# A change to a kernel

A Trainium2 kernel in raw Bass. Each change is traced through the code before it is run; then its result is given, and at the end why.

## The inputs

From the reference program:

~~~python
kernel_name = 'mk_sandwich_d1_jaxref_r4_2120cc'
_drawn_inputs = setup_inputs
def setup_inputs(seed: int=0):
    np.random.seed(seed)
    _w = jnp.asarray
    def _L0_attn_setup():
        import jax, jax.numpy as jnp
        import numpy as np
        DIM = 512
        HIDDEN = 1024
        BATCH = 4
        SEQ = 512
        key = jax.random.key(seed)
        ks = jax.random.split(key, 4)
        scale_in = 1.0 / np.sqrt(DIM)
        scale_out = 1.0 / np.sqrt(HIDDEN)
        return {'x': jax.random.normal(ks[0], (BATCH, SEQ, DIM), dtype=jnp.float32), 'W_in': jax.random.normal(ks[1], (HIDDEN, DIM), dtype=jnp.float32) * scale_in, 'b_in': jnp.zeros((HIDDEN,), dtype=jnp.float32), 'W_out': jax.random.normal(ks[2], (DIM, HIDDEN), dtype=jnp.float32) * scale_out, 'b_out': jnp.zeros((DIM,), dtype=jnp.float32), 'gamma': jnp.ones((HIDDEN,), dtype=jnp.float32), 'beta': jnp.zeros((HIDDEN,), dtype=jnp.float32)}
    _L0_attn_in = _L0_attn_setup()
    def _L0_ffn_setup():
        import jax, jax.numpy as jnp
        import numpy as np
        B, S, H, I = (1, 64, 512, 1536)
        def _quantized_matmul(x, w, scale):
            wq = w.astype(jnp.float8_e4m3fn).astype(x.dtype)
            y = jnp.einsum('bsi,io->bso', x, wq)
            return y * scale
        key = jax.random.key(seed)
        ks = jax.random.split(key, 7)
        return {'x': jax.random.normal(ks[0], (B, S, H), dtype=jnp.float32), 'gate_w': jax.random.normal(ks[1], (H, I), dtype=jnp.float32) * 0.02, 'up_w': jax.random.normal(ks[2], (H, I), dtype=jnp.float32) * 0.02, 'down_w': jax.random.normal(ks[3], (I, H), dtype=jnp.float32) * 0.02, 'gate_scale': jax.random.uniform(ks[4], (I,), dtype=jnp.float32, minval=0.5, maxval=1.5), 'up_scale': jax.random.uniform(ks[5], (I,), dtype=jnp.float32, minval=0.5, maxval=1.5), 'down_scale': jax.random.uniform(ks[6], (H,), dtype=jnp.float32, minval=0.5, maxval=1.5)}
    _L0_ffn_in = _L0_ffn_setup()
    _d = {'L0_attn_x': _L0_attn_in['x'], 'L0_attn_W_in': _L0_attn_in['W_in'], 'L0_attn_b_in': _L0_attn_in['b_in'], 'L0_attn_W_out': _L0_attn_in['W_out'], 'L0_attn_b_out': _L0_attn_in['b_out'], 'L0_attn_gamma': _L0_attn_in['gamma'], 'L0_attn_beta': _L0_attn_in['beta'], 'L0_ffn_gate_w': _L0_ffn_in['gate_w'], 'L0_ffn_up_w': _L0_ffn_in['up_w'], 'L0_ffn_down_w': _L0_ffn_in['down_w'], 'L0_ffn_gate_scale': _L0_ffn_in['gate_scale'], 'L0_ffn_up_scale': _L0_ffn_in['up_scale'], 'L0_ffn_down_scale': _L0_ffn_in['down_scale']}
    _x0 = _d['L0_attn_x']
    _d['L0_attn_x'] = jax.random.normal(jax.random.fold_in(jax.random.key(seed), 1), (2, 1024, 512), dtype=_x0.dtype)
    del _x0
    return _d
def setup_inputs(seed=0):
    import zlib
    import numpy as np
    out = dict(_drawn_inputs(seed))
    spreads = {'L0_attn_b_in': (0.0, 0.1),
     'L0_attn_b_out': (0.0, 0.1),
     'L0_attn_gamma': (1.0, 0.2),
     'L0_attn_beta': (0.0, 0.1)}
    factors = {}
    for name, (base, spread) in spreads.items():
        noise = np.random.default_rng([zlib.crc32(name.encode()), seed]).standard_normal(out[name].shape)
        drawn = base * np.exp(spread * noise) if base else spread * noise
        out[name] = jnp.asarray(drawn.astype(out[name].dtype))
    for name, factor in factors.items():
        out[name] = (out[name] * factor).astype(out[name].dtype)
    return out
~~~

## The kernel

This version passes the check below. Parts that the changes do not touch are left out, as marked.

~~~python
from contextlib import ExitStack
import concourse.bass as bass
from concourse import mybir
P = 128
F32 = mybir.dt.float32
F32R = mybir.dt.float32r
I32 = mybir.dt.int32
ALU = mybir.AluOpType
ACT = mybir.ActivationFunctionType
AX_X = mybir.AxisListType.X
LN_EPS = 1e-5
EXPONENT_BITS = 0x7F800000
LEAST_NORMAL = 2.0 ** -6
ROUNDING_CONSTANT = 1.5 * 2.0 ** 20
E4M3FN_OVERFLOW = 464.0
HUGE = 1e38
class Queue:
    def __init__(self):
        self.items = {"sync": [], "tensor": [], "vector": [], "scalar": [], "gpsimd": []}
        self.added = 0
    def add(self, engine, slot, emit, rank=1):
        self.added += 1
        self.items[engine].append((slot, rank, self.added, emit))
    def emit(self, engine, eng, n):
        for _, _, _, emit in sorted(self.items[engine], key=lambda item: item[:3]):
            emit(eng, n)
        take_out(eng)
TAKEN = {}
def take(eng, sem, count=1):
    seen = TAKEN.get(sem.name, (0, sem))[0] + count
    TAKEN[sem.name] = (seen, sem)
    eng.wait_ge(sem, seen)
def take_out_one(eng):
    if TAKEN:
        seen, sem = TAKEN.pop(next(iter(TAKEN)))
        eng.sem_inc(sem, -seen)
def take_out(eng):
    while TAKEN:
        take_out_one(eng)
def pass_on(eng, sem):
    eng.sem_inc(sem, 1)
def recurrent_sandwich_kernel(nc, x, w_in_t, w_out_t, b_in, beta, gamma, b_out, gate_w, up_w, down_w,
                              gate_scale, up_scale, down_scale, identity, out):
    batch, seq, dim = x.shape
    hidden = w_in_t.shape[1]
    inner = gate_w.shape[1]
    KD = dim // P
    KH = hidden // P
    KI = inner // P
    T = 128
    NB = seq // T
    CH = KH * batch
    TOK = batch * T
    SLICES = 4
    TS = T // SLICES
    HALF = dim // 2
# ... lines 57 to 59 left out
    with ExitStack() as ctx:
        def sb(name, shape, dt=F32):
            return ctx.enter_context(nc.sbuf_tensor(name, shape, dt))
        def ps(name, shape):
            return ctx.enter_context(nc.psum_tensor(name, shape, F32))
        def sem(name):
            return ctx.enter_context(nc.semaphore(name))
        w_in_sb = sb("w_in_sb", [P, KD, hidden])
        w_out_sb = sb("w_out_sb", [P, KH, dim])
        gate_q = sb("gate_q", [P, KD, inner], F32R)
        up_q = sb("up_q", [P, KD, inner], F32R)
# ... lines 71 to 76 left out
        gate_scale_cols = sb("gate_scale_cols", [P, KI])
        up_scale_sb = sb("up_scale_sb", [P, KI])
# ... lines 79 to 81 left out
        RAW = 3
# ... lines 83 to 92 left out
        NP = len(pieces)
# ... lines 94 to 98 left out
        pairs = sb("pairs", [P, T, CH, 2])
        states = sb("states", [P, CH, T])
        x_res = sb("x_res", [P, batch, dim])
# ... lines 102 to 104 left out
        x1_hi = sb("x1_hi", [P, KD, TOK], F32R)
        x1_lo = sb("x1_lo", [P, KD, TOK], F32R)
        NF = 3
        sigm = sb("sigm", [P, NF, TOK])
        gated = sb("gated", [P, NF, TOK])
        fused = sb("fused", [P, NF, TOK])
        fused_hi = sb("fused_hi", [P, NF, TOK], F32R)
        fused_lo = sb("fused_lo", [P, NF, TOK], F32R)
# ... lines 113 to 119 left out
        NG = 3
        gate_up = [ps(f"gate_up{i}", [P, 2, TOK]) for i in range(NG)]
# ... lines 122 to 127 left out
        s_raw_free = [sem(f"s_raw_free{i}") for i in range(RAW)]
        s_piece_ready = sem("s_piece_ready")
        s_converted = {who: sem(f"s_converted_by_{who}") for who in ("gpsimd", "vector")}
        s_pool_self = sem("s_pool_self")
        s_self = {w: sem(f"s_self_{w}") for w in ("x", "y", "r", "z", "fused", "pieces", "rounding", "setup")}
# ... lines 133 to 135 left out
        s_guarded = sem("s_guarded")
# ... lines 137 to 154 left out
        s_wide_free = [sem(f"s_wide_free{i}") for i in range(4)]
        s_gate_up_free = [sem(f"s_gate_up_free{i}") for i in range(NG)]
        s_y_psum = sem("s_y_psum")
        s_x_res = sem("s_x_res")
        s_x_res_free = sem("s_x_res_free")
        s_y_norm = sem("s_y_norm")
        s_x1 = sem("s_x1")
        s_x1_norm = sem("s_x1_norm")
# ... lines 163 to 165 left out
        s_x1_split = sem("s_x1_split")
        s_x1_split_free = sem("s_x1_split_free")
        s_gate_up = sem("s_gate_up")
        s_sigm = sem("s_sigm")
        s_fused = sem("s_fused")
        s_fused_free = sem("s_fused_free")
        s_fused_split = sem("s_fused_split")
        s_fused_split_free = sem("s_fused_split_free")
        s_z_psum = sem("s_z_psum")
        s_z_norm = sem("s_z_norm")
        s_out_ready = sem("s_out_ready")
# ... lines 177 to 180 left out
                def halves(eng, n, half=half):
                    eng.bn_stats(stats[w][:, b, half, :], src[:, b, half * HALF:(half + 1) * HALF]).then_inc(
                        s_self[w], 1)
                q.add("vector", halves_at[half], halves)
            def aggregate(eng, n):
                take(eng, s_self[w], 2)
                eng.bn_aggr(mean_var[w][:, b, :], stats[w][:, b, :, :].rearrange("p h s -> p (h s)")).then_inc(
                    s_mv[w], 1)
            q.add("vector", whole_at, aggregate)
            def root(eng, n):
                take(eng, s_mv[w])
                eng.tensor_scalar(var_eps[w][:, b:b + 1], mean_var[w][:, b, 1:2], LN_EPS, 1.0, ALU.add,
                                  ALU.mult).then_inc(s_pool_self, 1)
                take(eng, s_pool_self)
                eng.tensor_tensor(rstd[w][:, b:b + 1], var_eps[w][:, b:b + 1], minus_half[:, 0:1],
                                  ALU.pow).then_inc(s_rstd[w], 1)
            q.add("gpsimd", whole_at, root)
        def ln_apply(eng, w, dst, src, b):
            take(eng, s_rstd[w])
            return eng.tensor_scalar(dst[:, b, :], src[:, b, :], mean_var[w][:, b, 0:1], rstd[w][:, b:b + 1],
                                     ALU.subtract, ALU.mult)
        def setup(q):
            def loads(eng, n):
                eng.dma_start(x_in[:, :, :], x_blocks[0]).then_inc(s_x_in, 16)
                eng.dma_start(ident[:, :], identity).then_inc(s_ident_in, 16)
                eng.dma_start(cols[:, 0, :], b_in).then_inc(s_small_in, 16)
                eng.dma_start(cols[:, 1, :], beta).then_inc(s_small_in, 16)
                eng.dma_start(cols[:, 2, :], gamma).then_inc(s_small_in, 16)
                eng.dma_start(gate_scale_cols[:, :], gate_scale).then_inc(s_const_in, 16)
                eng.dma_start(up_scale_sb[:, :], up_scale).then_inc(s_const_in, 16)
                eng.dma_start(w_in_sb[:, :, :], w_in_t.rearrange("(k p) h -> p k h", p=P)).then_inc(s_w_in_in, 16)
            q.add("sync", 0, loads)
            def late_loads(eng, n):
                eng.dma_start(b_out_rows[:, :], b_out.to_broadcast([P, dim])).then_inc(s_const_in, 16)
                eng.dma_start(down_scale_rows[:, :], down_scale.to_broadcast([P, dim])).then_inc(s_const_in, 16)
                eng.dma_start(w_out_sb[:, :, :], w_out_t.rearrange("(k p) d -> p k d", p=P)).then_inc(s_w_out_in, 16)
            q.add("sync", 1, late_loads)
            def first_vector(eng, n):
                eng.memset(warm[:, :], 0.0).then_inc(s_warm, 1)
                eng.memset(factors[:, :, :], 0.0).then_inc(s_self["setup"], 1)
                eng.memset(pairs[:, 0, :, :], 0.0).then_inc(s_self["setup"], 1)
                take(eng, s_self["setup"], 2)
                pass_on(eng, s_setup)
            q.add("vector", 0, first_vector)
            def first_pool(eng, n):
                eng.memset(minus_half[:, :], -0.5).then_inc(s_pool_self, 1)
                take(eng, s_pool_self)
                take(eng, s_setup)
            q.add("gpsimd", 0, first_pool)
            def small_vector(eng, n):
                take(eng, s_small_in, 48)
                eng.tensor_tensor(u_bias[:, :], cols[:, 0, :], cols[:, 1, :], ALU.add).then_inc(s_self["setup"], 1)
                for b in range(batch):
                    eng.tensor_copy(factors[:, b:CH:batch, 1], cols[:, 2, :]).then_inc(s_self["setup"], 1)
                take(eng, s_self["setup"], 1 + batch)
                pass_on(eng, s_scale_ready)
            q.add("vector", 3, small_vector)
            def warm_up(eng, n):
                take(eng, s_warm)
                eng.activation(warm[:, 0:1], warm[:, 1:2], ACT.Sigmoid)
                take(eng, s_scale_ready)
            q.add("scalar", 0, warm_up)
        def by_pool(i):
            return i % 3 != 2
        GATE_UP_PIECES = NP - KI
        LAST_POOL_GATE_UP = max(i for i in range(GATE_UP_PIECES) if by_pool(i))
        assert not by_pool(GATE_UP_PIECES - 1) and not by_pool(NP - 1)
        def convert(q, i, slot):
            src, dst = pieces[i]
            r = i % RAW
            on_pool = by_pool(i)
            def load(eng, n):
                take(eng, s_raw_free[r])
                eng.dma_start(raw[:, r, :], src).then_inc(s_raw_in[r], 16)
            q.add("sync", slot, load)
            def binade(eng, n):
                take(eng, s_raw_in[r], 16)
                eng.tensor_scalar(rounder[:, r, :].bitcast(I32), raw[:, r, :].bitcast(I32), EXPONENT_BITS, None,
                                  ALU.bitwise_and).then_inc(s_self["pieces"], 1)
            q.add("vector", slot, binade)
            def peak(eng, n):
                eng.tensor_reduce(peaks[:, i:i + 1], raw[:, r, :], AX_X, ALU.max,
                                  apply_absolute_value=True).then_inc(s_self["pieces"], 1)
            q.add("vector", slot + 1, peak)
            def constant(eng, n):
                take(eng, s_self["pieces"], 2)
                eng.tensor_scalar(rounder[:, r, :], rounder[:, r, :], LEAST_NORMAL, ROUNDING_CONSTANT, ALU.max,
                                  ALU.mult).then_inc(s_piece_ready if on_pool else s_self["rounding"], 1)
            q.add("vector", slot + 2, constant)
            def add_constant(eng, n):
                me = s_pool_self if on_pool else s_self["rounding"]
                take(eng, s_piece_ready if on_pool else s_self["rounding"])
                eng.tensor_tensor(raw[:, r, :], raw[:, r, :], rounder[:, r, :], ALU.add).then_inc(me, 1)
            def take_off(eng, n):
                me = s_pool_self if on_pool else s_self["rounding"]
                take(eng, me)
                eng.tensor_tensor(dst, raw[:, r, :], rounder[:, r, :], ALU.subtract).then_inc(me, 1)
            def report(eng, n):
                take(eng, s_pool_self if on_pool else s_self["rounding"])
                if i < NP - RAW:
                    pass_on(eng, s_raw_free[r])
                if i == LAST_POOL_GATE_UP or i >= GATE_UP_PIECES:
                    pass_on(eng, s_converted["gpsimd" if on_pool else "vector"])
            who = "gpsimd" if on_pool else "vector"
            q.add(who, slot + 3, add_constant)
            q.add(who, slot + (3 if on_pool else 4), take_off)
            q.add(who, slot + (3 if on_pool else 5), report)
        def guard_weights(q, slot, first, end, poisoned):
            def steps(eng, n):
                def step(ins):
                    ins.then_inc(s_self["setup"], 1)
                    take(eng, s_self["setup"])
                step(eng.tensor_reduce(guard[:, 0:1], peaks[:, first:end], AX_X, ALU.max))
                step(eng.tensor_scalar(guard[:, 1:2], guard[:, 0:1], E4M3FN_OVERFLOW, E4M3FN_OVERFLOW, ALU.max,
                                       ALU.subtract))
                step(eng.tensor_scalar(guard[:, 2:3], guard[:, 1:2], HUGE, HUGE, ALU.mult, ALU.mult))
                step(eng.tensor_scalar(guard[:, 3:4], guard[:, 2:3], 0.0, None, ALU.mult))
                step(eng.tensor_tensor(poisoned, poisoned.bitcast(F32), guard[:, 3:4], ALU.add))
                pass_on(eng, s_guarded)
            q.add("vector", slot, steps)
        def before(q, at, load_next, first=False):
            for b in range(batch):
                if b == 0:
                    def arrived(eng, n):
                        take(eng, s_x_in, 16)
# ... lines 306 to 308 left out
                def norm(eng, n, b=b):
                    ln_apply(eng, "x", x_in, x_in, b).then_inc(s_x_norm, 1)
                q.add("vector", at["x_norm"][b], norm)
            if load_next is not None:
                def load(eng, n):
                    take(eng, s_x_in_free)
                    if isinstance(n, int):
                        src = x_blocks[load_next(n)]
                    else:
                        src = x_blocks[bass.ds(load_next(n), 1)].rearrange("o t b d -> (o t) b d")
                    eng.dma_start(x_in[:, :, :], src).then_inc(s_x_in, 16)
                q.add("sync", at["t1_copy"][-1], load)
            for b in range(batch):
                bank = gate_up[b][:, :, :].rearrange("p v t -> p (v t)")
                def transposes(eng, n, b=b, bank=bank):
                    if first and b == 0:
                        take(eng, s_ident_in, 16)
                    take(eng, s_x_norm)
                    take(eng, s_gate_up_free[b])
                    for k in range(KD):
                        ins = eng.transpose(bank[:, k * P:(k + 1) * P], x_in[:, b, k * P:(k + 1) * P],
                                            ident[:, :])
                    ins.then_inc(s_t1, 1)
                q.add("tensor", at["t1"], transposes)
                for half in range(2):
                    def copy(eng, n, b=b, bank=bank, half=half):
                        if half == 0:
                            take(eng, s_t1)
                            if b == 0:
                                take(eng, s_x_norm_t_free)
                            if b == batch - 1:
                                pass_on(eng, s_x_in_free)
                        ks = slice(half * KD // 2, (half + 1) * KD // 2)
                        ins = eng.copy(x_norm_t[:, ks, b * P:(b + 1) * P],
                                       bank[:, half * HALF:(half + 1) * HALF].rearrange("p (k t) -> p k t", t=P))
                        if half == 1:
                            ins.then_inc(s_x_norm_t, 1)
                    q.add("scalar", at["t1_copy"][2 * b + half], copy)
            for m in range(KH // 2):
                bank = m % 2
                def project(eng, n, m=m, bank=bank):
# ... lines 350 to 356 left out
                    for jj in range(2):
                        j = 2 * m + jj
                        for k in range(KD):
                            ins = eng.matmul(wide[bank][:, jj * TOK:(jj + 1) * TOK],
                                             w_in_sb[:, k, j * P:(j + 1) * P], x_norm_t[:, k, :],
                                             start=(k == 0), stop=(k == KD - 1))
                    ins.then_inc(s_u_psum, 1)
                q.add("tensor", at["u"][m], project)
                for jj in range(2):
                    def add_bias(eng, n, m=m, bank=bank, jj=jj):
# ... lines 367 to 376 left out
                        if jj == 1:
                            ins.then_inc(s_wide_free[bank] if m < KH // 2 - 1 else s_u_rows, 1)
                    q.add("scalar", at["u_copy"][m] + jj, add_bias)
            def relay_u(eng, n):
                take(eng, s_u_rows)
                pass_on(eng, s_wide_free[(KH // 2 - 1) % 2])
            q.add("gpsimd", at["pairs"], relay_u)
        def place_u(q, slot, s):
            def place(eng, n):
                ts = slice(s * TS, (s + 1) * TS)
                ins = eng.tensor_scalar(pairs[:, ts, :, 1].rearrange("p t c -> p c t"), u_rows[:, :, ts], 0.0, 1.0,
                                          ALU.add, ALU.mult)
                if s < SLICES - 1:
                    ins.then_inc(s_pairs_u, 1)
                else:
                    ins.then_inc(s_pool_self, 1)
                    take(eng, s_pool_self)
                    pass_on(eng, s_pairs_u)
                    pass_on(eng, s_u_rows_free)
            q.add("gpsimd", slot, place)
        def recurrence(q):
            for t in range(T):
                def pre_activation(eng, n, t=t):
                    if t:
                        take(eng, s_state)
                    if t % TS == 0:
                        if t:
                            pass_on(eng, s_slice_done)
                        take(eng, s_pairs_u)
                    eng.tensor_tensor_scan(preact[:, t % 2, :, :].rearrange("p c k -> p (c k)"),
                                           factors[:, :, :].rearrange("p c k -> p (c k)"),
                                           pairs[:, t, :, :].rearrange("p c k -> p (c k)"), 0.0, ALU.mult,
                                           ALU.add).then_inc(s_preact, 1)
                    take_out_one(eng)
                q.add("vector", t, pre_activation, rank=-2)
                def state(eng, n, t=t):
                    if t % TS == 0:
                        take(eng, s_slice_copied)
                    take(eng, s_preact)
                    eng.activation(pairs[:, (t + 1) % T, :, 0], preact[:, t % 2, :, 1], ACT.Tanh).then_inc(s_state, 1)
                    take_out_one(eng)
                q.add("scalar", t, state, rank=-1)
            def end_vector(eng, n):
                take(eng, s_state)
                pass_on(eng, s_slice_done)
            q.add("vector", T, end_vector, rank=2)
        def copy_states(q, slot, s):
            def collect(eng, n):
                take(eng, s_slice_done)
                if s == 0:
                    take(eng, s_states_free)
                first, last = s * TS + 1, (s + 1) * TS + 1
                end = min(last, T)
                ins = eng.tensor_scalar(states[:, :, first - 1:end - 1],
                                        pairs[:, first:end, :, 0].rearrange("p t c -> p c t"), 0.0, 1.0, ALU.add,
                                        ALU.mult)
                if last > T:
                    ins = eng.tensor_scalar(states[:, :, T - 1:T],
                                            pairs[:, 0:1, :, 0].rearrange("p t c -> p c t"), 0.0, 1.0, ALU.add,
                                            ALU.mult)
                    ins.then_inc(s_pool_self, 1)
                    take(eng, s_pool_self)
                    pass_on(eng, s_states)
                    pass_on(eng, s_slice_copied)
                else:
                    ins.then_inc(s_slice_copied, 1)
            q.add("gpsimd", slot, collect)
        LAG = 2
        def down_chunk(q, i, slot, first=False):
            f = i % NF
            def products(eng, n):
                take(eng, s_fused_split)
                if first:
                    take(eng, s_converted["gpsimd" if by_pool(GATE_UP_PIECES + i) else "vector"])
                    if i == KI - 1:
                        take(eng, s_guarded)
                for b in range(batch):
                    if i == 0:
                        take(eng, s_wide_free[2 + b])
                    for part in (fused_hi, fused_lo):
                        ins = eng.matmul(wide[2 + b][:, :], part[:, f, b * P:(b + 1) * P], down_q[:, i, :],
                                         start=(i == 0 and part is fused_hi),
                                         stop=(i == KI - 1 and part is fused_lo))
                    if i == KI - 1:
                        ins.then_inc(s_z_psum, 1)
                if i < KI - 1:
                    ins.then_inc(s_fused_split_free, 1)
            q.add("tensor", slot, products)
        def after(q, at, first=False):
            def load_residual(eng, n):
                take(eng, s_x_res_free)
                if isinstance(n, int):
                    src = x_blocks[n - 1]
                else:
                    src = x_blocks[bass.ds(n - 1, 1)].rearrange("o t b d -> (o t) b d")
                eng.dma_start(x_res[:, :, :], src).then_inc(s_x_res, 16)
            q.add("sync", 0, load_residual)
            for b in range(batch):
                def project(eng, n, b=b):
                    if b == 0:
                        if first:
                            take(eng, s_w_out_in, 16)
                        take(eng, s_states)
                    take(eng, s_wide_free[b])
                    for j in range(KH):
                        ins = eng.matmul(wide[b][:, :], states[:, j * batch + b, :], w_out_sb[:, j, :],
                                         start=(j == 0), stop=(j == KH - 1))
                    ins.then_inc(s_y_psum, 1)
                q.add("tensor", at["y"][b], project)
                for half in range(2):
                    def add_bias(eng, n, b=b, half=half):
                        hs = slice(half * HALF, (half + 1) * HALF)
                        if half == 0:
                            take(eng, s_y_psum)
                            if b == batch - 1:
                                pass_on(eng, s_states_free)
                        eng.tensor_tensor(y[:, b, hs], wide[b][:, hs], b_out_rows[:, hs],
                                          ALU.add).then_inc(s_self["y"], 1)
                    q.add("vector", at["y_copy"][b] + half, add_bias)
                def free_bank(eng, n, b=b):
                    take(eng, s_self["y"], 2)
                    pass_on(eng, s_wide_free[b])
# ... lines 499 to 501 left out
                def norm(eng, n, b=b):
                    ln_apply(eng, "y", y, y, b).then_inc(s_y_norm, 1)
                q.add("vector", at["y_norm"][b], norm)
                def residual(eng, n, b=b):
                    take(eng, s_y_norm)
                    if b == 0:
                        take(eng, s_x_res, 16)
                    eng.tensor_tensor(x_res[:, b, :], y[:, b, :], x_res[:, b, :], ALU.add).then_inc(s_x1, 1)
                q.add("gpsimd", at["y_norm"][b], residual)
                def arrived(eng, n, b=b):
                    take(eng, s_x1)
# ... lines 513 to 515 left out
                def norm2(eng, n, b=b):
                    take(eng, s_x1_norm_free)
                    ln_apply(eng, "r", x1_norm, x_res, b).then_inc(s_x1_norm, 1)
# ... lines 519 to 521 left out
                def transposes(eng, n, b=b, bank=bank):
                    take(eng, s_x1_norm)
                    take(eng, s_wide_free[bank])
                    for k in range(KD):
                        ins = eng.transpose(wide[bank][:, k * P:(k + 1) * P], x1_norm[:, b, k * P:(k + 1) * P],
                                            ident[:, :])
                    ins.then_inc(s_t2, 1)
                q.add("tensor", t2, transposes)
                for half in range(2):
                    ks = slice(half * KD // 2, (half + 1) * KD // 2)
                    def high(eng, n, b=b, bank=bank, half=half, ks=ks):
                        if half == 0:
                            take(eng, s_t2)
                            pass_on(eng, s_x1_norm_free)
                            if b == 0:
                                take(eng, s_x1_split_free)
                        eng.copy(x1_hi[:, ks, b * P:(b + 1) * P],
                                 wide[bank][:, half * HALF:(half + 1) * HALF].rearrange("p (k t) -> p k t", t=P)
                                 ).then_inc(s_x1_hi, 1)
                    q.add("scalar", at["t2_high"][b] + half, high)
                for half in range(2):
                    ks = slice(half * KD // 2, (half + 1) * KD // 2)
                    def low(eng, n, b=b, bank=bank, half=half, ks=ks):
                        if half == 0:
                            take(eng, s_x1_hi, 2)
                        ins = eng.tensor_tensor(
                            x1_lo[:, ks, b * P:(b + 1) * P],
                            wide[bank][:, half * HALF:(half + 1) * HALF].rearrange("p (k t) -> p k t", t=P),
                            x1_hi[:, ks, b * P:(b + 1) * P].bitcast(F32), ALU.subtract)
                        if half == 1:
                            ins.then_inc(s_x1_split, 1)
                    q.add("vector", at["t2_high"][b] + 2 + half, low)
            def keep(eng, n):
                eng.tensor_scalar(x1[:, :, :].rearrange("p b d -> p (b d)"),
                                  x_res[:, :, :].rearrange("p b d -> p (b d)"), 0.0, 1.0, ALU.add,
                                  ALU.mult).then_inc(s_pool_self, 1)
                take(eng, s_pool_self)
                pass_on(eng, s_x_res_free)
            q.add("gpsimd", at["keep"], keep)
            def gate_up_chunk(i):
                g = i % NG
                slot = at["ffn"] + 3.65 * i + 1.82 * max(0, i - LAG)
                def products(eng, n):
                    if i == 0:
                        take(eng, s_x1_split, batch)
                        for b in range(batch):
                            pass_on(eng, s_wide_free[2 + b])
                        if first:
                            take(eng, s_guarded)
                            take(eng, s_converted["gpsimd"])
                    take(eng, s_gate_up_free[g])
                    for v, w_q in enumerate((gate_q, up_q)):
                        for k in range(KD):
                            for part in (x1_hi, x1_lo):
                                ins = eng.matmul(gate_up[g][:, v, :], w_q[:, k, i * P:(i + 1) * P], part[:, k, :],
                                                 start=(k == 0 and part is x1_hi),
                                                 stop=(k == KD - 1 and part is x1_lo))
                    ins.then_inc(s_gate_up, 1)
                q.add("tensor", slot, products)
                f = i % NF
                def sigmoid(eng, n):
                    take(eng, s_gate_up)
                    if i == KI - 1:
                        pass_on(eng, s_x1_split_free)
                    eng.activation(sigm[:, f, :], gate_up[g][:, 0, :], ACT.Sigmoid,
                                   scale=gate_scale_cols[:, i:i + 1]).then_inc(s_sigm, 1)
                q.add("scalar", int(slot + 4.5), sigmoid)
                def silu(eng, n):
                    take(eng, s_sigm)
                    eng.scalar_tensor_tensor(out=gated[:, f, :], in0=gate_up[g][:, 0, :],
                                             scalar=gate_scale_cols[:, i:i + 1], in1=sigm[:, f, :], op0=ALU.mult,
                                             op1=ALU.mult).then_inc(s_self["fused"], 1)
                q.add("vector", int(slot + 6), silu)
                def times_up(eng, n):
                    take(eng, s_self["fused"])
                    take(eng, s_fused_free)
                    eng.scalar_tensor_tensor(out=fused[:, f, :], in0=gate_up[g][:, 1, :],
                                             scalar=up_scale_sb[:, i:i + 1], in1=gated[:, f, :], op0=ALU.mult,
                                             op1=ALU.mult).then_inc(s_fused, 1)
                q.add("vector", int(slot + 7), times_up)
                def split(eng, n):
                    take(eng, s_fused)
                    pass_on(eng, s_gate_up_free[g])
                    take(eng, s_fused_split_free)
                    eng.tensor_scalar(fused_hi[:, f, :], fused[:, f, :], 0.0, 1.0, ALU.add,
                                      ALU.mult).then_inc(s_pool_self, 1)
                    take(eng, s_pool_self)
                    eng.tensor_tensor(fused_lo[:, f, :], fused[:, f, :], fused_hi[:, f, :].bitcast(F32),
                                      ALU.subtract).then_inc(s_pool_self, 1)
                    take(eng, s_pool_self)
                    pass_on(eng, s_fused_free)
                    pass_on(eng, s_fused_split)
                q.add("gpsimd", int(slot + 7), split)
                return slot
            for i in range(KI):
                slot = gate_up_chunk(i)
                if i >= LAG:
                    down_chunk(q, i - LAG, slot + 3.6, first)
            for i in range(KI - LAG, KI):
                down_chunk(q, i, slot + 6, first)
        def tail(q, at, last=False):
            for b in range(batch):
                c = at["z_copy"][b]
                for half in range(2):
                    def rescale(eng, n, b=b, half=half):
                        hs = slice(half * HALF, (half + 1) * HALF)
                        if half == 0 and b == 0:
                            take(eng, s_out_stored, 16)
                        if half == 0:
                            take(eng, s_z_psum)
                            if b == batch - 1:
                                pass_on(eng, s_fused_split_free)
                        eng.tensor_tensor(z[:, b, hs], wide[2 + b][:, hs], down_scale_rows[:, hs],
                                          ALU.mult).then_inc(s_self["z"], 1)
                    q.add("vector", c + half, rescale)
                def free_bank(eng, n, b=b):
                    take(eng, s_self["z"], 2)
                    pass_on(eng, s_wide_free[2 + b])
                q.add("vector", c + 2, free_bank)
                ln_stats(q, at["z_halves"][b], at["z_whole"][b], "z", z, b)
                def norm(eng, n, b=b):
                    ln_apply(eng, "z", z, z, b).then_inc(s_z_norm, 1)
                q.add("vector", at["z_norm"][b], norm)
                def residual(eng, n, b=b):
                    take(eng, s_z_norm)
                    ins = eng.tensor_tensor(z[:, b, :], z[:, b, :], x1[:, b, :], ALU.add)
                    if b == batch - 1:
                        ins.then_inc(s_out_ready, 1)
                q.add("gpsimd", at["z_norm"][b], residual)
            def store(eng, n):
                take(eng, s_out_ready)
                if isinstance(n, int):
                    dst = out_blocks[n - 2]
                else:
                    dst = out_blocks[bass.ds(n - 2, 1)].rearrange("o t b d -> (o t) b d")
                eng.dma_start(dst, z[:, :, :]).then_inc(s_last_stored if last else s_out_stored, 16)
            q.add("sync", at["z_norm"][-1] + 1, store)
        AT_BEFORE = {"x_halves": ((0, 1), (2, 3)), "x_whole": (4, 4), "x_norm": (11, 12), "t1": 14,
                     "t1_copy": (20, 21, 22, 23), "u": (38, 45, 52, 61), "u_copy": (45, 53, 61, 69), "pairs": 71}
        AT_AFTER = {"y": (0, 16), "y_copy": (20, 38), "y_norm": (26, 45), "r": (28, 49), "r_norm": (34, 55),
                    "t2": (51, 60), "t2_high": (54, 63), "ffn": 68, "keep": 80}
        AT_TAIL = {"z_copy": (24, 26), "z_halves": ((30, 31), (32, 33)), "z_whole": (35, 35),
                   "z_norm": (41, 42)}
        START_BEFORE = {"x_halves": ((0, 1), (2, 3)), "x_whole": (4, 4), "x_norm": (11, 12), "t1": 20,
                        "t1_copy": (22, 23, 24, 25), "u": (26, 34, 42, 50), "u_copy": (34, 42, 50, 58), "pairs": 60}
        def period(n, scan, next_block, last_block, finished, load_next=None, pieces_at=None):
            q = Queue()
            if last_block:
                copy_states(q, 0, SLICES - 1)
            if scan:
                place_u(q, 0, SLICES - 1)
                recurrence(q)
                for s in range(SLICES - 1):
                    copy_states(q, (40, 66, 97)[s], s)
            if finished:
                tail(q, AT_TAIL, last=(n == NB + 1))
            if next_block:
                before(q, AT_BEFORE, load_next)
                for s in range(SLICES - 1):
                    place_u(q, (72, 73, 98)[s], s)
            if last_block:
                after(q, AT_AFTER, first=(n == 1))
            if pieces_at:
                for i, slot in pieces_at:
                    convert(q, i, slot)
            return q
        start = Queue()
        setup(start)
        before(start, START_BEFORE, lambda n: 1, first=True)
        for s in range(SLICES - 1):
            place_u(start, START_BEFORE["pairs"], s)
        EARLY = 10
# ... lines 694 to 699 left out
        second = period(1, True, True, True, False, lambda n: n + 2)
        second.add("vector", 0, lambda eng, n: take(eng, s_const_in, 64), rank=-3)
        guard_weights(second, 18, 0, GATE_UP_PIECES, up_q[:, KD - 1, inner - 1:inner])
        for i in range(KI):
            convert(second, GATE_UP_PIECES + i, 3 * i if i < KI // 2 else 58 + 5 * (i - KI // 2))
        guard_weights(second, 100, GATE_UP_PIECES, NP, down_q[:, KI - 1, dim - 1:dim])
        periods.append((second, 1, 1))
        periods.append((period(2, True, True, True, True, lambda n: n + 2), 2, NB - 4))
        periods.append((period(NB - 2, True, True, True, True), NB - 2, 1))
        periods.append((period(NB - 1, True, False, True, True), NB - 1, 1))
        periods.append((period(NB, False, False, True, True), NB, 1))
        periods.append((period(NB + 1, False, False, False, True), NB + 1, 1))
        def run(name, eng):
            for q, n, turns in periods:
                if turns == 1:
                    q.emit(name, eng, n)
                else:
                    with eng.Fori(n, n + turns) as turn:
                        q.emit(name, eng, turn)
        block = ctx.enter_context(nc.Block())
        @block.sync
        def _(eng):
            for s in s_raw_free + [s_x_res_free]:
                eng.sem_inc(s, 1)
            run("sync", eng)
            eng.wait_ge(s_last_stored, 16)
        @block.tensor
        def _(eng):
            for s in s_wide_free + s_gate_up_free:
                eng.sem_inc(s, 1)
            run("tensor", eng)
        @block.vector
        def _(eng):
            for s, count in ((s_x1_norm_free, batch), (s_fused_free, NF), (s_out_stored, 16)):
                eng.sem_inc(s, count)
            run("vector", eng)
        @block.scalar
        def _(eng):
            for s, count in ((s_x_norm_t_free, 1), (s_u_rows_free, 1), (s_x1_split_free, 1),
                             (s_slice_copied, SLICES)):
                eng.sem_inc(s, count)
            run("scalar", eng)
        @block.gpsimd
        def _(eng):
            for s, count in ((s_states_free, 1), (s_fused_split_free, NF)):
                eng.sem_inc(s, count)
            run("gpsimd", eng)
def kernel(**inputs):
# ... lines 748 to 752 left out
    def columns(v):
        return _np.ascontiguousarray(v.reshape(-1, P).T)
# ... lines 755 to 772 left out
    args = [nc.dram_tensor(name, v.shape, _mybir.dt.from_np(v.dtype), kind="ExternalInput").ap()
            for name, v in arrays.items()]
    shape = a["L0_attn_x"].shape
    args.append(nc.dram_tensor("out", shape, _mybir.dt.float32, kind="ExternalOutput").ap())
# ... lines 777 to 780 left out
~~~

## The check

Each version is built for the chip and then run in the instruction-level simulator with its race detector on. The run must end, and the outputs must be finite and agree with the reference within bounds. A version can fail by a data race, a semaphore race, a deadlock, NaN or inf, wrong values, a read of memory that it has not written, or a refusal by the build. The simulator fills memory that was never written with NaN and refuses most reads of bytes that still belong to an earlier tile.

## Change 1, to the kernel above

~~~diff
--- before.py
+++ after.py
@@ -441,15 +441,15 @@
                 else:
                     ins.then_inc(s_slice_copied, 1)
             q.add("gpsimd", slot, collect)
-        LAG = 2
+        LAG = 3
+        GATE_UP_SLOTS = 3.75
+        DOWN_SLOTS = 1.87
         def down_chunk(q, i, slot, first=False):
             f = i % NF
             def products(eng, n):
                 take(eng, s_fused_split)
                 if first:
                     take(eng, s_converted["gpsimd" if by_pool(GATE_UP_PIECES + i) else "vector"])
-                    if i == KI - 1:
-                        take(eng, s_guarded)
                 for b in range(batch):
                     if i == 0:
                         take(eng, s_wide_free[2 + b])
@@ -462,9 +462,85 @@
                 if i < KI - 1:
                     ins.then_inc(s_fused_split_free, 1)
             q.add("tensor", slot, products)
+        def gate_up_products(q, i, slot, first=False):
+            g = i % NG
+            def products(eng, n):
+                if i == 0:
+                    take(eng, s_x1_split, batch)
+                    for b in range(batch):
+                        pass_on(eng, s_wide_free[2 + b])
+                    if first:
+                        take(eng, s_guarded)
+                        take(eng, s_converted["gpsimd"])
+                take(eng, s_gate_up_free[g])
+                for v, w_q in enumerate((gate_q, up_q)):
+                    for k in range(KD):
+                        for part in (x1_hi, x1_lo):
+                            ins = eng.matmul(gate_up[g][:, v, :], w_q[:, k, i * P:(i + 1) * P], part[:, k, :],
+                                             start=(k == 0 and part is x1_hi),
+                                             stop=(k == KD - 1 and part is x1_lo))
+                ins.then_inc(s_gate_up, 1)
+            q.add("tensor", slot, products)
+        def gate_up_use(q, i, sigmoid_at, silu_at, up_at, split_at):
+            g = i % NG
+            f = i % NF
+            def sigmoid(eng, n):
+                take(eng, s_gate_up)
+                if i == KI - 1:
+                    pass_on(eng, s_x1_split_free)
+                eng.activation(sigm[:, f, :], gate_up[g][:, 0, :], ACT.Sigmoid,
+                               scale=gate_scale_cols[:, i:i + 1]).then_inc(s_sigm, 1)
+            q.add("scalar", sigmoid_at, sigmoid)
+            def silu(eng, n):
+                take(eng, s_sigm)
+                eng.scalar_tensor_tensor(out=gated[:, f, :], in0=gate_up[g][:, 0, :],
+                                         scalar=gate_scale_cols[:, i:i + 1], in1=sigm[:, f, :], op0=ALU.mult,
+                                         op1=ALU.mult).then_inc(s_self["fused"], 1)
+            q.add("vector", silu_at, silu)
+            def times_up(eng, n):
+                take(eng, s_self["fused"])
+                take(eng, s_fused_free)
+                eng.scalar_tensor_tensor(out=fused[:, f, :], in0=gate_up[g][:, 1, :],
+                                         scalar=up_scale_sb[:, i:i + 1], in1=gated[:, f, :], op0=ALU.mult,
+                                         op1=ALU.mult).then_inc(s_fused, 1)
+            q.add("vector", up_at, times_up)
+            def split(eng, n):
+                take(eng, s_fused)
+                pass_on(eng, s_gate_up_free[g])
+                take(eng, s_fused_split_free)
+                eng.tensor_scalar(fused_hi[:, f, :], fused[:, f, :], 0.0, 1.0, ALU.add,
+                                  ALU.mult).then_inc(s_pool_self, 1)
+                take(eng, s_pool_self)
+                eng.tensor_tensor(fused_lo[:, f, :], fused[:, f, :], fused_hi[:, f, :].bitcast(F32),
+                                  ALU.subtract).then_inc(s_pool_self, 1)
+                take(eng, s_pool_self)
+                pass_on(eng, s_fused_free)
+                pass_on(eng, s_fused_split)
+            q.add("gpsimd", split_at, split)
+        CHUNKS_IN_TIME = KI - 1
+        DOWN_IN_TIME = CHUNKS_IN_TIME - LAG
+        def ffn(q, at, whole, first=False):
+            chunks = KI if whole else CHUNKS_IN_TIME
+            for i in range(chunks):
+                slot = at["ffn"] + GATE_UP_SLOTS * i + DOWN_SLOTS * max(0, i - LAG)
+                gate_up_products(q, i, slot, first)
+                if i >= LAG:
+                    down_chunk(q, i - LAG, slot + GATE_UP_SLOTS, first)
+                if whole or i < CHUNKS_IN_TIME - 1:
+                    c = int(slot + 4.7)
+                    gate_up_use(q, i, c, c + 2, c + 3, c + 3)
+            if whole:
+                for i in range(KI - LAG, KI):
+                    down_chunk(q, i, slot + 6)
+        def ffn_rest(q, at):
+            gate_up_products(q, KI - 1, -2)
+            gate_up_use(q, KI - 2, *at["next_to_last"])
+            gate_up_use(q, KI - 1, *at["last"])
+            for i in range(DOWN_IN_TIME, KI):
+                down_chunk(q, i, -1 if i < KI - 2 else at["down"])
         def after(q, at, first=False):
             def load_residual(eng, n):
-                take(eng, s_x_res_free)
+                take(eng, s_x_res_free, 2)
                 if isinstance(n, int):
                     src = x_blocks[n - 1]
                 else:
@@ -533,6 +609,8 @@
                         if half == 0:
                             take(eng, s_t2)
                             pass_on(eng, s_x1_norm_free)
+                            if b == batch - 1:
+                                pass_on(eng, s_x_res_free)
                             if b == 0:
                                 take(eng, s_x1_split_free)
                         eng.copy(x1_hi[:, ks, b * P:(b + 1) * P],
@@ -558,67 +636,6 @@
                 take(eng, s_pool_self)
                 pass_on(eng, s_x_res_free)
             q.add("gpsimd", at["keep"], keep)
-            def gate_up_chunk(i):
-                g = i % NG
-                slot = at["ffn"] + 3.65 * i + 1.82 * max(0, i - LAG)
-                def products(eng, n):
-                    if i == 0:
-                        take(eng, s_x1_split, batch)
-                        for b in range(batch):
-                            pass_on(eng, s_wide_free[2 + b])
-                        if first:
-                            take(eng, s_guarded)
-                            take(eng, s_converted["gpsimd"])
-                    take(eng, s_gate_up_free[g])
-                    for v, w_q in enumerate((gate_q, up_q)):
-                        for k in range(KD):
-                            for part in (x1_hi, x1_lo):
-                                ins = eng.matmul(gate_up[g][:, v, :], w_q[:, k, i * P:(i + 1) * P], part[:, k, :],
-                                                 start=(k == 0 and part is x1_hi),
-                                                 stop=(k == KD - 1 and part is x1_lo))
-                    ins.then_inc(s_gate_up, 1)
-                q.add("tensor", slot, products)
-                f = i % NF
-                def sigmoid(eng, n):
-                    take(eng, s_gate_up)
-                    if i == KI - 1:
-                        pass_on(eng, s_x1_split_free)
-                    eng.activation(sigm[:, f, :], gate_up[g][:, 0, :], ACT.Sigmoid,
-                                   scale=gate_scale_cols[:, i:i + 1]).then_inc(s_sigm, 1)
-                q.add("scalar", int(slot + 4.5), sigmoid)
-                def silu(eng, n):
-                    take(eng, s_sigm)
-                    eng.scalar_tensor_tensor(out=gated[:, f, :], in0=gate_up[g][:, 0, :],
-                                             scalar=gate_scale_cols[:, i:i + 1], in1=sigm[:, f, :], op0=ALU.mult,
-                                             op1=ALU.mult).then_inc(s_self["fused"], 1)
-                q.add("vector", int(slot + 6), silu)
-                def times_up(eng, n):
-                    take(eng, s_self["fused"])
-                    take(eng, s_fused_free)
-                    eng.scalar_tensor_tensor(out=fused[:, f, :], in0=gate_up[g][:, 1, :],
-                                             scalar=up_scale_sb[:, i:i + 1], in1=gated[:, f, :], op0=ALU.mult,
-                                             op1=ALU.mult).then_inc(s_fused, 1)
-                q.add("vector", int(slot + 7), times_up)
-                def split(eng, n):
-                    take(eng, s_fused)
-                    pass_on(eng, s_gate_up_free[g])
-                    take(eng, s_fused_split_free)
-                    eng.tensor_scalar(fused_hi[:, f, :], fused[:, f, :], 0.0, 1.0, ALU.add,
-                                      ALU.mult).then_inc(s_pool_self, 1)
-                    take(eng, s_pool_self)
-                    eng.tensor_tensor(fused_lo[:, f, :], fused[:, f, :], fused_hi[:, f, :].bitcast(F32),
-                                      ALU.subtract).then_inc(s_pool_self, 1)
-                    take(eng, s_pool_self)
-                    pass_on(eng, s_fused_free)
-                    pass_on(eng, s_fused_split)
-                q.add("gpsimd", int(slot + 7), split)
-                return slot
-            for i in range(KI):
-                slot = gate_up_chunk(i)
-                if i >= LAG:
-                    down_chunk(q, i - LAG, slot + 3.6, first)
-            for i in range(KI - LAG, KI):
-                down_chunk(q, i, slot + 6, first)
         def tail(q, at, last=False):
             for b in range(batch):
                 c = at["z_copy"][b]
@@ -646,7 +663,9 @@
                     take(eng, s_z_norm)
                     ins = eng.tensor_tensor(z[:, b, :], z[:, b, :], x1[:, b, :], ALU.add)
                     if b == batch - 1:
-                        ins.then_inc(s_out_ready, 1)
+                        ins.then_inc(s_pool_self, 1)
+                        take(eng, s_pool_self)
+                        pass_on(eng, s_out_ready)
                 q.add("gpsimd", at["z_norm"][b], residual)
             def store(eng, n):
                 take(eng, s_out_ready)
@@ -656,12 +675,13 @@
                     dst = out_blocks[bass.ds(n - 2, 1)].rearrange("o t b d -> (o t) b d")
                 eng.dma_start(dst, z[:, :, :]).then_inc(s_last_stored if last else s_out_stored, 16)
             q.add("sync", at["z_norm"][-1] + 1, store)
-        AT_BEFORE = {"x_halves": ((0, 1), (2, 3)), "x_whole": (4, 4), "x_norm": (11, 12), "t1": 14,
-                     "t1_copy": (20, 21, 22, 23), "u": (38, 45, 52, 61), "u_copy": (45, 53, 61, 69), "pairs": 71}
-        AT_AFTER = {"y": (0, 16), "y_copy": (20, 38), "y_norm": (26, 45), "r": (28, 49), "r_norm": (34, 55),
-                    "t2": (51, 60), "t2_high": (54, 63), "ffn": 68, "keep": 80}
-        AT_TAIL = {"z_copy": (24, 26), "z_halves": ((30, 31), (32, 33)), "z_whole": (35, 35),
-                   "z_norm": (41, 42)}
+        AT_BEFORE = {"x_halves": ((3, 4), (5, 8)), "x_whole": (9, 9), "x_norm": (14, 15), "t1": 23,
+                     "t1_copy": (25, 26, 27, 28), "u": (43, 50, 58, 66), "u_copy": (51, 59, 67, 74), "pairs": 75}
+        AT_REST = {"next_to_last": (0, 1, 2, 2), "last": (4, 6, 7, 7), "down": 24}
+        AT_AFTER = {"y": (0, 28), "y_copy": (23, 44), "y_norm": (30, 52), "r": (34, 55), "r_norm": (42, 61),
+                    "t2": (57, 65), "t2_high": (60, 68), "ffn": 73, "keep": 65}
+        AT_TAIL = {"z_copy": (28, 32), "z_halves": ((37, 38), (39, 40)), "z_whole": (41, 41),
+                   "z_norm": (58, 59)}
         START_BEFORE = {"x_halves": ((0, 1), (2, 3)), "x_whole": (4, 4), "x_norm": (11, 12), "t1": 20,
                         "t1_copy": (22, 23, 24, 25), "u": (26, 34, 42, 50), "u_copy": (34, 42, 50, 58), "pairs": 60}
         def period(n, scan, next_block, last_block, finished, load_next=None, pieces_at=None):
@@ -672,15 +692,18 @@
                 place_u(q, 0, SLICES - 1)
                 recurrence(q)
                 for s in range(SLICES - 1):
-                    copy_states(q, (40, 66, 97)[s], s)
+                    copy_states(q, (46, 74, 97)[s], s)
+            if finished and n <= NB:
+                ffn_rest(q, AT_REST)
             if finished:
                 tail(q, AT_TAIL, last=(n == NB + 1))
             if next_block:
                 before(q, AT_BEFORE, load_next)
                 for s in range(SLICES - 1):
-                    place_u(q, (72, 73, 98)[s], s)
+                    place_u(q, (75, 76, 98)[s], s)
             if last_block:
                 after(q, AT_AFTER, first=(n == 1))
+                ffn(q, AT_AFTER, whole=not scan, first=(n == 1))
             if pieces_at:
                 for i, slot in pieces_at:
                     convert(q, i, slot)
@@ -703,6 +726,11 @@
         for i in range(KI):
             convert(second, GATE_UP_PIECES + i, 3 * i if i < KI // 2 else 58 + 5 * (i - KI // 2))
         guard_weights(second, 100, GATE_UP_PIECES, NP, down_q[:, KI - 1, dim - 1:dim])
+        def last_weights(eng, n):
+            for i in range(DOWN_IN_TIME, KI):
+                take(eng, s_converted["gpsimd" if by_pool(GATE_UP_PIECES + i) else "vector"])
+            take(eng, s_guarded)
+        second.add("tensor", T, last_weights)
         periods.append((second, 1, 1))
         periods.append((period(2, True, True, True, True, lambda n: n + 2), 2, NB - 4))
         periods.append((period(NB - 2, True, True, True, True), NB - 2, 1))
@@ -719,7 +747,7 @@
         block = ctx.enter_context(nc.Block())
         @block.sync
         def _(eng):
-            for s in s_raw_free + [s_x_res_free]:
+            for s in s_raw_free + [s_x_res_free, s_x_res_free]:
                 eng.sem_inc(s, 1)
             run("sync", eng)
             eng.wait_ge(s_last_stored, 16)
~~~

### Trace

1. The hunks, in the diff's order.
 - LAG goes from 2 to 3 and the slot pitches become 3.75 and 1.87. `down_chunk` loses its `s_guarded` take.
 - `gate_up_chunk` splits into `gate_up_products` and `gate_up_use`, driven by `ffn` and `ffn_rest`. Chunk 11's products, the uses of chunks 10 and 11, and downs 8 to 11 move to the next period.
 - `load_residual` takes 2 of `s_x_res_free`; the scalar `high` step adds one increment.
 - The tail residual signals `s_pool_self`, takes it, then passes on `s_out_ready`.
 - The slot tables change: `keep` 80 to 65, `copy_states` (46, 74, 97), `place_u` (75, 76, 98).
 - `last_weights` goes on the tensor queue of `second`; sync starts `s_x_res_free` at 2.

2. Shapes: dim 512, hidden 1024, inner 1536, batch 2, seq 1024, so KD 4, KI 12, NB 8, TOK 256. CHUNKS_IN_TIME is 11 and DOWN_IN_TIME is 8. A period issues products 0..10, uses 0..9 and downs 0..7 (`i - LAG` for i = 3..10). The rest issues product 11, uses 10 and 11, downs 8..11. Nothing is lost or doubled.

3. Does every deferred part get its rest? Periods 1 to 7 have scan true, so `whole` is false; periods 2 to 8 have `finished` and `n <= NB`. Period 8 runs the rest of period 7 and then `whole=True`; its downs are 0..8 inside the loop and 9..11 at `slot + 6`. Period 9 only has the tail. The pairing is complete.

4. Fused buffers, f = i % 3, with LAG equal to NF. `s_fused_split_free` starts at 3. Split 9 needs seven returns, downs 0..6. Split 10, in the next period, needs down 7; split 11 needs down 8, on tensor at -1. Split 3 needs down 0, which waits only on split 0. On tensor the order is product 3, down 0, product 4, down 1, so product i follows down i-4 and no circle forms. Sigmoid slots give c = 77 for chunk 0 and 88 for chunk 3, with split 0 at 80; chunk 9 has c = 122 and split at 125. Each wait of a split for an earlier down points to a lower slot or to the period before.

5. Can increments of `s_fused_split_free` be confused, as tensor and vector both give it? Vector's comes at the last `s_z_psum`, after down 11. The next down 0 comes after t2, whose `take(eng, s_wide_free[bank])` for the last b gets the token returned by vector's `free_bank` after that pass. The increments are ordered.

6. Gate/up banks. Product 11 uses g = 2 and takes the token from split 8. The t1 transposes at 23 use banks 0 and 1, whose tokens come from split 9 and split 10 (gpsimd slot 2). Chunk 0 at 73 needs bank 0 back from the t1 user; that return is in left-out lines of `project`, but the tensor order t1 23, u 43, ffn 73 matches the earlier order. sigm[f] is protected too: sigmoid i waits on product i, which waits on split i-3, behind silu and times_up i-3.

7. The open accumulation in wide[2] and wide[3] now crosses a period. Does anything use those banks in between? Tensor order is product 11 (-2), downs 8, 9 (-1), y0 (0), t1 (23), downs 10, 11 (24), y1 (28), u0 (43), u1 (50), t2 (57), u2, t2 (65), u3, chunk 0. y and u use wide[0] and wide[1]; chunk 0 hands back wide[2 + b], fitting t2 in those banks, though the line that sets `bank` is left out. Vector's z copies at 28 and 32 free them before t2. The Trainium skill says a `first_mm` matmul clears bits only in its own bank, so y and u do not disturb the open sums.

8. x1_hi and x1_lo stay live into the next period. `high` at scalar 60 takes `s_x1_split_free`, which sigmoid 11 at scalar slot 4 passes after taking the product's increment. Period 1 uses the initial token. The old data is finished with.

9. x1 itself: the tail reads it at gpsimd 58 and 59, and `keep` overwrites it at 65. Is the write behind the read? The residual now does `ins.then_inc(s_pool_self, 1)` and `take(eng, s_pool_self)` before `keep`. The Trainium skill calls GpSimd FIFO per core, and each core handles its own partitions in both instructions. b = 0 precedes b = 1. That closes it, and `s_out_ready` now follows completion as well.

10. Does `keep` at 65 read x_res before the residual add at 52 finishes? The tail's self wait at 59 covers later periods. In period 1 there is no tail, but the r `root` waits `s_mv`, which descends from `s_x1`. Its exact slot is left out; vector's norm at 61 consumes its result, consistent with an earlier slot.

11. x_res reload. `keep` now ends earlier than norm2's possible reads, so a single token would be too few. The second comes from `high` for b = 1 after both t2 signals, hence after both norm2s. A wait for 2 needs both engines, and neither can increment again until the reload. Start value: two increments by sync. The count is sound.

12. Weights in `second`. Products 0..10 follow the first guard. Downs 0..7 take their own conversions; `last_weights` at 128, after down 7 at 127.34, takes conversions 8..11 and the second `s_guarded`. Pieces 9 and 10 are gpsimd, 8 and 11 vector, in order. Down 11 reads the poisoned column in period 2, after that take. The removed guard wait is thus replaced.

13. Recurrence copies. Slices end at t = 32, 64, 96; copies sit at 46, 74, 97 and overwrites of `pairs` by `place_u` at 75, 76, 98, each behind its copy. `relay_u` at 75 was added before `place_u` at 75. `s_states_free` comes from vector 44, before the copy at 46. u copies at 51, 59, 67, 74 follow u at 43, 50, 58, 66. No backward wait appears. `silu` at c+2 and `times_up` at c+3 stay adjacent, since c advances by at least 3.

14. Cross-period counts: `take_out` subtracts only what an engine waited for, so the spare `s_gate_up` increment of chunk 10 and splits 8 and 9 survive to the next period.

15. No operand or buffer is new, and the sums keep their order. The riskiest new access is `keep` writing x1 at 65 after the tail's read; `take(eng, s_pool_self)` in the residual closes it. The left-out ln and project slots remain a small doubt. The forecast is a pass.

Verdict before the run: it passes the check (chance of passing: 85 in 100).

### Result

The version passed the check.

## Why change 1 passed

A near version failed with a data race:

~~~text
RaceCondition: Single-core race (core 0)
WRITE(x_res) without proper synchronization with prior op READ(x_res) which is DVE instruction #578, but this WRITE is only synchronized with DVE instructions through #575. The current op is SDMA packets on HWDGE queue of SP (qSPDynamicHW) engines 0,1,2,3,4,5,6,7,8,9,10,11,12,13,14,15 (#54 on engine 0).
[cut]
~~~

From that version to this one:

~~~diff
--- before.py
+++ after.py
@@ -541,5 +541,5 @@
         def after(q, at, first=False):
             def load_residual(eng, n):
-                take(eng, s_x_res_free)
+                take(eng, s_x_res_free, 2)
                 if isinstance(n, int):
                     src = x_blocks[n - 1]
@@ -610,4 +610,6 @@
                             take(eng, s_t2)
                             pass_on(eng, s_x1_norm_free)
+                            if b == batch - 1:
+                                pass_on(eng, s_x_res_free)
                             if b == 0:
                                 take(eng, s_x1_split_free)
@@ -746,5 +748,5 @@
         @block.sync
         def _(eng):
-            for s in s_raw_free + [s_x_res_free]:
+            for s in s_raw_free + [s_x_res_free, s_x_res_free]:
                 eng.sem_inc(s, 1)
             run("sync", eng)
~~~

The change pulls `keep` from slot 80 to 65, and that is where it could most easily have broken. In the passing kernel, split 0 stood on gpsimd at slot 75, ahead of `keep`. Its `take(eng, s_fused)` follows `times_up`, which stands behind both `norm2` reads of `x_res` on vector, so the single increment from `keep` covered them. Split 0 now stands at 80, behind `keep`, so that increment no longer says that vector has finished the last `norm2`.

The second increment restores this. `high` for `b == batch - 1` takes `s_t2`, whose transposes took `s_x1_norm`, which `norm2` increments; then it does `pass_on(eng, s_x_res_free)`. `load_residual` takes 2, and sync starts the semaphore at 2.

The near version lacks these lines. Its message reports a DMA write of `x_res` on the SP queue ordered with DVE only through #575, while DVE #578 reads `x_res`; #578 is likely `norm2` for the last b. The rule, from the code and the message: a buffer's reload has to be ordered after the last read of every engine that reads it, here by waiting for two increments that between them follow all those reads. The rest holds because chunk 11's products, the uses of chunks 10 and 11 and downs 8 to 11 run in the next period behind their own semaphores.

The trace in hindsight. The forecast was right. Step 11 decided it: it saw that one token is too few and traced the second through `high` and the t2 signals. It did not name what had protected the passing kernel, split 0 at slot 75 ahead of `keep` at 80. Step 15 called `keep` writing x1 the riskiest new access; the near version's run shows a failure at the `x_res` reload instead. No step's conclusion is false, but step 4 is loose where it says that down 0 "waits only on split 0": down 0 also does `take(eng, s_wide_free[2 + b])` and, in period 1, takes its `s_converted` increment. Step 6 rests partly on the left-out `project`, step 7 on the left-out line that sets `bank`, and step 10 on the left-out slot of the r statistics. The pass settles these doubts for the simulator; a run on the chip is not run.

To carry over. When a step that frees a buffer for reloading is moved earlier on its queue, list the waits that it used to stand behind, and check that every other engine's last read of the buffer still reaches the load through some increment.
